# A change to a kernel

A Trainium2 kernel in raw Bass for eight cores. Each change is traced through the code before it is run; then its result is given, and at the end why.

## The inputs

The reference program's inputs, by name, type and shape, before any split over the cores:

~~~text
x: float32 [16, 128, 256]
ctx_2048: float32 [16, 128, 256]
mask_BxS2_bk0: bool [16, 128]
L0_attn_ln_g: float32 [256]
L0_attn_ln_b: float32 [256]
L0_attn_Wq: float32 [256, 256]
L0_attn_bq: float32 [256]
L0_attn_Wk: float32 [256, 256]
L0_attn_bk: float32 [256]
L0_attn_Wv: float32 [256, 256]
L0_attn_bv: float32 [256]
L0_attn_Wo: float32 [256, 256]
L0_attn_bo: float32 [256]
L0_xattn_norm_w: float32 [256]
L0_xattn_wq: float32 [256, 256]
L0_xattn_wk: float32 [256, 256]
L0_xattn_wv: float32 [256, 256]
L0_xattn_wo: float32 [256, 256]
L0_xattn_wg: float32 [256, 256]
L0_ffn_gate_w: float32 [8, 256]
L0_ffn_wd: float32 [8, 64, 256]
L0_ffn_bd: float32 [8, 64]
L0_ffn_wu: float32 [8, 256, 64]
L0_ffn_bu: float32 [8, 256]
L0_ffn_ws_d: float32 [64, 256]
L0_ffn_bs_d: float32 [64]
L0_ffn_ws_u: float32 [256, 64]
L0_ffn_bs_u: float32 [256]
~~~

## The kernel

This version passes the check below. Parts that the changes do not touch are left out, as marked.

~~~python
import concourse.bass as bass
from concourse import mybir
from contextlib import ExitStack
F32 = mybir.dt.float32
BF16 = mybir.dt.bfloat16
U8 = mybir.dt.uint8
ALU = mybir.AluOpType
ACT = mybir.ActivationFunctionType
AX = mybir.AxisListType
CORES = 8
BATCH = 16
NB = BATCH // CORES
P = 128
D = 256
KC = D // P
NH = 16
DH = D // NH
NR = 4
NJ = 2
HJ = NH // NJ
NE = 8
BD = 64
EC = NE * BD // P
HALF = KC * P
SCALE = DH ** -0.5
BIG = -1.0e30
EPS_LN = 1e-5
EPS_RMS = 1e-6
def decoder_layer(nc, x, ctx_in, mask_rows_in, mask_cols_in, cols_in, rows_in, wa_in, wo_a_in, wb_in, wdn_in,
                  wup_in, wsu_in, bsd_in, out):
    es = ExitStack()
    with es:
        def sb(name, shape, dt=F32):
            return es.enter_context(nc.sbuf_tensor(name, shape, dt))
        def sem(name):
            return es.enter_context(nc.semaphore(name))
        def each(name, shape, dt=F32):
            return [sb(f"{name}{b}", shape, dt) for b in range(NB)]
        def sems(names):
            return [[sem(f"{n}{b}") for b in range(NB)] for n in names.split()]
        identf = sb("identf", [P, P])
        identb = sb("identb", [P, P], BF16)
        ones = sb("ones", [P, P])
        warm_bf = sb("warm_bf", [P, P], BF16)
        neg_half = sb("neg_half", [P, 2])
        causal = sb("causal", [P, P], BF16)
        head_row = sb("head_row", [P, HJ, P], BF16)
        parity = sb("parity", [P, 2])
        other = sb("other", [P, 2])
        other_big = sb("other_big", [P, 2])
        expert_row = sb("expert_row", [P, EC, P], BF16)
        wa = sb("wa", [P, 3, KC, D])
        wo_a = sb("wo_a", [P, KC, D])
        wb = sb("wb", [P, 5, KC, D])
        wdn = sb("wdn", [P, KC, NE * BD + BD + NE])
        wup = sb("wup", [P, EC, D])
# ... lines 57 to 71 left out
        key_bias = sb("key_bias", [P, NB])
        mask_t = each("mask_t", [P, 2, P])
        x_in, xn, x_bo = (each(n, [P, D]) for n in ("x_in", "xn", "x_bo"))
        c_t = sb("c_t", [P, NB, KC, P])
        t1, t2, t3 = (each(n, [P, KC, P]) for n in ("t1_", "t2_", "t3_"))
        q_a, q_b = (each(n, [P, KC, 2, P]) for n in ("q_a", "q_b"))
        k_a, k_b = (each(n, [P, KC, P]) for n in ("k_a", "k_b"))
        q_m, k_m = (each(n, [P, 2, KC, P], BF16) for n in ("q_m", "k_m"))
        v_a, v_b = (each(n, [P, NH // 2, 3, DH]) for n in ("v_a", "v_b"))
        den_a = sb("den_a", [P, 3, DH])
        den_b = each("den_b", [P, 3, DH])
        nm = each("nm", [P, NJ, HJ], BF16)
        nmt = each("nmt", [P, NJ, P], BF16)
        e = each("e", [P, NR, KC, 2, P])
        rec = each("rec", [P, HALF])
        o_t = each("o_t", [P, KC, P])
        y_a, y_b, z_b, gate, x1, xr, x2, x2_b, o_out = (each(n, [P, D]) for n in (
            "y_a", "y_b", "z_b", "gate", "x1_", "xr", "x2_", "x2_b", "o_out"))
        st_x, st_a, st_b, st_c = (each(n, [P, 6]) for n in ("st_x", "st_a", "st_b", "st_c"))
        mv_x, mv_a, mv_b, mv_c = (each(n, [P, 2]) for n in ("mv_x", "mv_a", "mv_b", "mv_c"))
        ve_x, ve_b, ve_c, rs_x, rs_b, rs_c = (each(n, [P, 1]) for n in ("ve_x", "ve_b", "ve_c", "rs_x", "rs_b", "rs_c"))
        ve_a, rs_a = (each(n, [P, 2]) for n in ("ve_a", "rs_a"))
        warm = sb("warm", [P, 1])
        lg, top8, is_above, is_second, count, taken, chosen, side, comb = (
            each(n, [P, NE]) for n in "lg top8 is_above is_second count taken chosen side comb".split())
        gap, above = (each(n, [P, 1]) for n in ("gap", "above"))
        rth = each("rth", [P, 3])
        comb4 = each("comb4", [P, 1 + 3, NE], BF16)
        comb4_t = each("comb4_t", [P, P], BF16)
        h, hc = (each(n, [P, EC, P]) for n in ("h", "hc"))
        hs = each("hs", [P, P])
        S = es.enter_context(nc.psum_tensor("S", [P, NR, KC, 2, P], F32))
        GA, GB = ([es.enter_context(nc.psum_tensor(f"{n}{b}", [P, 512], F32)) for b in range(NB)] for n in ("GA", "GB"))
        (vec_ld, mask_ld, c_ld, wqk_ld, wv_ld, woa_ld, rows_ld, wkv_ld, wqg_ld, wob_ld, wdn_ld, wup_ld,
         wsu_ld, bsd_ld) = (sem(n) for n in "vec_ld mask_ld c_ld wqk_ld wv_ld woa_ld rows_ld wkv_ld wqg_ld "
                            "wob_ld wdn_ld wup_ld wsu_ld bsd_ld".split())
        x_ld, = sems("x_ld")
        out_st = sem("out_st")
        (warm_ok, fill_ok, ident_ok, pattern_ok, bias_ok, keys_ok) = (
            sem(n) for n in "warm_ok fill_ok ident_ok pattern_ok bias_ok keys_ok".split())
        (max_mm, nm_ok, mt_mm, mt_sb, s_mm, e_ok, sum_mm, att_mm, o_ok, wo_mm) = sems(
            "max_mm nm_ok mt_mm mt_sb s_mm e_ok sum_mm att_mm o_ok wo_mm")
        (vex_ok, rsx_ok, xn_ok, xbo_ok, t1_mm, t1_sb, qka_mm, qka0_sb, qka1_sb, va_mm, va_sb, em_ok, vea_ok, rsa_ok,
         xr_ok) = sems("vex_ok rsx_ok xn_ok xbo_ok t1_mm t1_sb qka_mm qka0_sb qka1_sb va_mm va_sb em_ok vea_ok rsa_ok "
                       "xr_ok")
        (kb_mm, kb_sb, vb_mm, vb_sb, den_ok, km_ok, t2_mm, t2_sb, qb_mm, qm_ok, qb0_sb, qb1_sb, gate_mm, gate_ok, veb_ok, rsb_ok,
         x2_ok, x2b_ok) = sems("kb_mm kb_sb vb_mm vb_sb den_ok km_ok t2_mm t2_sb qb_mm qm_ok qb0_sb qb1_sb gate_mm gate_ok "
                               "veb_ok rsb_ok x2_ok x2b_ok")
        (t3_mm, t3_sb, lg_mm, lg_sb, h_mm, h_ok, hs_mm, hs_ok, gap_ok, rth_ok, comb_ok, ct_mm, ct_sb, ce_mm, hc_ok,
         up_mm, vec_ok, rsc_ok, out_ok) = sems(
             "t3_mm t3_sb lg_mm lg_sb h_mm h_ok hs_mm hs_ok gap_ok rth_ok comb_ok ct_mm ct_sb ce_mm hc_ok "
             "up_mm vec_ok rsc_ok out_ok")
        def job(n, j):
            return n * NJ + j + 1
        def chunks(t):
            return t.rearrange("p (c t) -> p c t", c=KC)
        def bank(r):
            return S[:, r, :, :, :].rearrange("p c a k -> p (c a k)")
        def up_bank(b):
            return (GA[0], bank(3))[b][:, 0:D]
        def spread_bank(b):
            return (GB[0], bank(1))[b]
        def flat(t):
            return t.rearrange("p c t -> p (c t)")
        def pairs(t):
            return t.rearrange("p (h a d) -> p h a d", a=2, d=DH)
        block = es.enter_context(nc.Block())
        @block.sync
        def _(sp):
            def load(dst, src, loaded):
                sp.dma_start(dst, src).then_inc(loaded, 16)
            load(x_in[0][:, :], x[0], x_ld[0])
# ... lines 144 to 147 left out
            load(wb[:, 2:4], wb_in[:, 2:4], wkv_ld)
            load(mask_u8[:, :, :].rearrange("p b k -> p (b k)"), mask_rows_in.to_broadcast([P, NB * P]), mask_ld)
            load(maskc_u8[:, :], mask_cols_in, mask_ld)
            load(wo_a[:, :, :], wo_a_in, woa_ld)
            load(row_bc[:, :, :].rearrange("p a n -> p (a n)"), rows_in.to_broadcast([P, 3 * D]), rows_ld)
            load(wb[:, 0:2], wb_in[:, 0:2], wqg_ld)
            load(wb[:, 4], wb_in[:, 4], wob_ld)
# ... lines 155 to 163 left out
        def _(pool):
            gp = nc.gpsimd
            def rstd(b, ve, rs, ve_ok, rs_ok):
                pool.wait_ge(ve_ok[b], 1)
                gp.tensor_tensor(rs[b][:, :], ve[b][:, :], neg_half[:, 0:rs[b].shape[1]], ALU.pow).then_inc(rs_ok[b], 1)
            def residual_a(b):
                if b == 0:
                    pool.wait_ge(rows_ld, 16)
                pool.wait_ge(xn_ok[b], 1)
                gp.tensor_tensor(x_bo[b][:, :], x_in[b][:, :], row_bc[:, 0, :], ALU.add).then_inc(xbo_ok[b], 1)
            def residual_c(b):
                pool.wait_ge(x2_ok[b], 1)
                gp.tensor_tensor(x2_b[b][:, :], x2[b][:, :], row_bc[:, 1, :], ALU.add).then_inc(x2b_ok[b], 1)
            def counted_keys(b):
                if b == 0:
                    pool.wait_ge(keys_ok, 1)
                gp.tensor_tensor(den_b[b][:, 0::2, :], den_a[:, 0::2, :],
                                 counted[:, b:b + 1].unsqueeze(1).to_broadcast([P, 2, DH]), ALU.mult).then_inc(den_ok[b], 1)
            def drop_later_keys(b, j):
                pool.wait_ge(e_ok[b], job(0, j))
                weights = e[b][:, 2 * j:2 * j + 2, :, :, :].rearrange("p r c a q -> p (r c a) q")
                gp.affine_select(out=weights, in_=weights, compare_op=ALU.is_ge, fill=0.0, base=0, pattern=[[0, HJ], [1, P]],
                                 channel_multiplier=-1).then_inc(em_ok[b], 1)
            gp.memset(identf[:, :], 0.0)
            gp.memset(identb[:, :], 0.0).then_inc(ident_ok, 1)
            pool.wait_ge(ident_ok, 1)
            for ident in (identf, identb):
                last = gp.affine_select(out=ident[:, :], in_=ident[:, :], compare_op=ALU.not_equal, fill=1.0,
                                        base=0, pattern=[[-1, P]], channel_multiplier=1)
            last.then_inc(ident_ok, 1)
            gp.memset(causal[:, :], 0.0)
            gp.memset(head_row[:, :, :], 1.0).then_inc(pattern_ok, 1)
            pool.wait_ge(fill_ok, 1)
            rstd(0, ve_x, rs_x, vex_ok, rsx_ok)
            pool.wait_ge(pattern_ok, 1)
            gp.affine_select(out=causal[:, :], in_=causal[:, :], compare_op=ALU.is_ge, fill=BIG,
                             base=0, pattern=[[-1, P]], channel_multiplier=1)
            gp.affine_select(out=head_row[:, :, :], in_=head_row[:, :, :], compare_op=ALU.is_equal, fill=0.0,
                             base=0, pattern=[[1, HJ], [0, P]], channel_multiplier=-1).then_inc(pattern_ok, 1)
            rstd(1, ve_x, rs_x, vex_ok, rsx_ok)
            for b in range(NB):
                gp.memset(v_a[b][:, :, 1, :], 0.0)
                gp.memset(v_b[b][:, :, 1, :], 0.0)
                gp.memset(den_b[b][:, 1, :], 0.0).then_inc(den_ok[b], 1)
            gp.memset(expert_row[:, :, :], 0.0).then_inc(pattern_ok, 1)
            for part in range(1 + 3):
                pool.wait_ge(pattern_ok, 3 + part)
                view = expert_row[:, :, :].rearrange("e j (a b) -> e j a b", a=2)
                gp.affine_select(out=view, in_=view, compare_op=ALU.not_equal, fill=0.5, base=NE * part,
                                 pattern=[[2, EC], [1, 2], [0, BD]], channel_multiplier=-1).then_inc(pattern_ok, 1)
            drop_later_keys(0, 0)
            drop_later_keys(0, 1)
            counted_keys(0)
            counted_keys(1)
            residual_a(0)
            residual_a(1)
# ... lines 220 to 226 left out
            residual_c(1)
            rstd(0, ve_c, rs_c, vec_ok, rsc_ok)
            rstd(1, ve_c, rs_c, vec_ok, rsc_ok)
        @block.scalar
        def _(act):
            ac = nc.scalar
            act.dma_start(vecs[:, :], cols_in).then_inc(vec_ld, 16)
            act.wait_ge(fill_ok, 1)
            ac.activation(warm[:, :], neg_half[:, 0:1], ACT.Exp)
            act.wait_ge(vec_ld, 16)
            def normed_a(b):
                act.wait_ge(t1_mm[b], 1)
                ac.activation(t1[b][:, 0, :], GA[b][:, 0:P], ACT.Identity, scale=g_col[:, 0:1],
                              bias=b_col[:, 0:1]).then_inc(t1_sb[b], 1)
            def queries_keys_a(b):
                if b == 0:
                    act.wait_ge(bias_ok, 1)
                act.wait_ge(qka_mm[b], 1)
                for a in range(2):
                    ac.activation(q_a[b][:, 0, a, :], GB[b][:, 0:P], ACT.Identity, scale=parity[:, a:a + 1],
                                  bias=bq_par[:, 0, a:a + 1])
                ac.activation(k_a[b][:, 0, :], GB[b][:, P:2 * P], ACT.Identity, bias=bk_col[:, 0:1]).then_inc(qka0_sb[b], 1)
            def values_b(b):
                if b == 0:
                    act.wait_ge(keys_ok, 1)
                act.wait_ge(vb_mm[b], 1)
                ac.activation(v_b[b][:, :, 0::2, :], pairs((bank(1), GA[0])[b][:, 0:D]), ACT.Copy,
                              scale=valid[:, b:b + 1]).then_inc(vb_sb[b], 1)
            def keys_b(b):
                act.wait_ge(kb_mm[b], 1)
                ac.activation(flat(k_b[b][:, :, :]), (bank(0), GA[1])[b][:, 0:HALF], ACT.Copy).then_inc(kb_sb[b], 1)
            def turned_maxima(n, b, j):
                act.wait_ge(mt_mm[b], job(n, j))
                ac.activation(nmt[b][0:HJ, j, :], S[0:HJ, 2 * j, 0, 0, 0:P // 2].bitcast(BF16), ACT.Copy).then_inc(mt_sb[b], 1)
            def weights(n, b, j):
                act.wait_ge(s_mm[b], job(n, j))
                ac.activation(e[b][:, 2 * j:2 * j + 2, :, :, :].rearrange("p r c a q -> p (r c a q)"),
                              S[:, 2 * j:2 * j + 2, :, :, :].rearrange("p r c a q -> p (r c a q)"), ACT.Exp,
                              scale=SCALE, bias=(0.0, key_bias[:, b:b + 1])[n]).then_inc(e_ok[b], 1)
            def normed_b(b):
                act.wait_ge(t2_mm[b], 1)
                ac.activation(t2[b][:, 0, :], GA[b][:, 0:P], ACT.Copy, scale=nw_col[:, 0:1]).then_inc(t2_sb[b], 1)
            def queries_b(b):
                act.wait_ge(qb_mm[b], 1)
                for a in range(2):
                    last = ac.activation(q_m[b][:, a, 0, :], GB[b][:, 0:P], ACT.Identity,
                                         scale=parity[:, a:a + 1], bias=other[:, a:a + 1])
                last.then_inc(qm_ok[b], 1)
                for a in range(2):
                    last = ac.activation(q_b[b][:, 0, a, :], GB[b][:, 0:P], ACT.Copy, scale=parity[:, a:a + 1])
                last.then_inc(qb0_sb[b], 1)
            def gate_b(b):
                act.wait_ge(gate_mm[b], 1)
                ac.activation(gate[b][:, :], GA[b][:, 0:D], ACT.Tanh, scale=0.5).then_inc(gate_ok[b], 1)
            def share_of_two(b):
                act.wait_ge(gap_ok[b], 1)
                ac.activation(rth[b][:, 0:1], gap[b][:, :], ACT.Tanh, scale=0.5).then_inc(rth_ok[b], 1)
            def turned_x2():
                act.wait_ge(t3_mm[1], 1)
                ac.activation(t3[1][:, 0, :], GA[1][:, 0:P], ACT.Copy).then_inc(t3_sb[1], 1)
            def shared_inner(b):
                if b == 0:
                    act.wait_ge(bsd_ld, 16)
                act.wait_ge(hs_mm[b], 1)
                ac.activation(hs[b][0:BD, :], GB[b][0:BD, 0:P], ACT.Gelu, bias=bsd_col[:, :]).then_inc(hs_ok[b], 1)
            def inner(b):
                act.wait_ge(h_mm[b], 1)
                for j in range(EC):
                    last = ac.activation(h[b][:, j, :], GA[b][:, j * P:(j + 1) * P], ACT.Gelu, bias=bd_col[:, j:j + 1])
                last.then_inc(h_ok[b], 1)
            normed_a(0)
            queries_keys_a(0)
            normed_a(1)
            queries_keys_a(1)
            turned_maxima(0, 0, 0)
            turned_maxima(0, 0, 1)
            weights(0, 0, 0)
            weights(0, 0, 1)
            turned_maxima(0, 1, 0)
            turned_maxima(0, 1, 1)
            weights(0, 1, 0)
            weights(0, 1, 1)
            normed_b(0)
            keys_b(0)
            queries_b(0)
            values_b(0)
            gate_b(0)
            turned_maxima(1, 0, 0)
            keys_b(1)
            turned_maxima(1, 0, 1)
            values_b(1)
            weights(1, 0, 0)
            normed_b(1)
            weights(1, 0, 1)
            queries_b(1)
            gate_b(1)
            turned_maxima(1, 1, 0)
            turned_maxima(1, 1, 1)
            weights(1, 1, 0)
            weights(1, 1, 1)
            ac.activation(warm[:, :], neg_half[:, 0:1], ACT.Gelu)
            share_of_two(0)
            shared_inner(0)
            inner(0)
# ... lines 331 to 335 left out
        def _(dve):
            v = nc.vector
            def statistics(b, y, st, mv, ve, ve_ok, rms=False):
                v.bn_stats(st[b][:, :], y[b][:, :])
                dve.drain()
                v.bn_aggr(mv[b][:, :], st[b][:, :])
                dve.drain()
                last = v.tensor_scalar(ve[b][:, 0:1], mv[b][:, 1:2], EPS_LN, None, ALU.add)
                if rms:
                    last = v.tensor_scalar(ve[b][:, 1:2], mv[b][:, 1:2], 1.0 + EPS_RMS, EPS_RMS * EPS_LN, ALU.mult, ALU.add)
                last.then_inc(ve_ok[b], 1)
            def normed(b, dst, y, mv, rs, i=0):
                return v.tensor_scalar(dst[b][:, :], y[b][:, :], mv[b][:, 0:1], rs[b][:, i:i + 1], ALU.subtract, ALU.mult)
            def statistics_x(b):
                dve.wait_ge(x_ld[b], 16)
                statistics(b, x_in, st_x, mv_x, ve_x, vex_ok)
            def norm_x(b):
                dve.wait_ge(rsx_ok[b], 1)
                normed(b, xn, x_in, mv_x, rs_x).then_inc(xn_ok[b], 1)
            def normed_a(b):
                dve.wait_ge(t1_mm[b], 1)
                v.tensor_scalar(t1[b][:, 1, :], GB[b][:, 0:P], g_col[:, 1:2], b_col[:, 1:2], ALU.mult,
                                ALU.add).then_inc(t1_sb[b], 1)
            def queries_keys_a(b):
                dve.wait_ge(qka_mm[b], 2)
                for a in range(2):
                    v.tensor_scalar(q_a[b][:, 1, a, :], GA[b][:, 0:P], parity[:, a:a + 1], bq_par[:, 1, a:a + 1], ALU.mult, ALU.add)
                v.tensor_scalar(k_a[b][:, 1, :], GA[b][:, P:2 * P], bk_col[:, 1:2], None, ALU.add).then_inc(qka1_sb[b], 1)
            def normed_b(b):
                dve.wait_ge(t2_mm[b], 1)
                v.tensor_scalar(t2[b][:, 1, :], GB[b][:, 0:P], nw_col[:, 1:2], None, ALU.mult).then_inc(t2_sb[b], 1)
            def queries_b(b):
                dve.wait_ge(qb_mm[b], 2)
                for a in range(2):
                    last = v.tensor_scalar(q_m[b][:, a, 1, :], GA[b][:, 0:P], parity[:, a:a + 1], other[:, a:a + 1],
                                           ALU.mult, ALU.add)
                last.then_inc(qm_ok[b], 1)
                for a in range(2):
                    last = v.tensor_scalar(q_b[b][:, 1, a, :], GA[b][:, 0:P], parity[:, a:a + 1], None, ALU.mult)
                last.then_inc(qb1_sb[b], 1)
            def values_a(b):
                if b == 0:
                    dve.wait_ge(rows_ld, 16)
                dve.wait_ge(va_mm[b], 1)
                v.tensor_tensor(v_a[b][:, :, 0::2, :], pairs(GA[b][:, 0:D]), pairs(row_bc[:, 2, :]), ALU.add).then_inc(va_sb[b], 1)
            def maxima(n, b, j):
                dve.wait_ge(max_mm[b], job(n, j))
                v.tensor_reduce(nm[b][:, j, :], S[:, 2 * j:2 * j + 2, :, :, :].rearrange("p r c a k -> p (r c a) k"),
                                op=ALU.max, axis=AX.X, negate=True).then_inc(nm_ok[b], 1)
            def attended(n, b):
                dve.wait_ge(sum_mm[b], n + 1)
                v.reciprocal(rec[b][:, :], GA[b][:, 0:HALF])
                dve.drain()
                dve.wait_ge(att_mm[b], n + 1)
                v.tensor_tensor(flat(o_t[b][:, :, :]), GB[b][:, 0:HALF], rec[b][:, :], ALU.mult).then_inc(o_ok[b], 1)
            def add_a(b):
                dve.wait_ge(xbo_ok[b], 1)
                dve.wait_ge(wo_mm[b], 1)
                v.tensor_tensor(y_a[b][:, :], GB[b][:, 0:D], x_bo[b][:, :], ALU.add)
                dve.drain()
                statistics(b, y_a, st_a, mv_a, ve_a, vea_ok, rms=True)
            def norm_a(b):
                dve.wait_ge(rsa_ok[b], 1)
                normed(b, xr, y_a, mv_a, rs_a, 1).then_inc(xr_ok[b], 1)
                normed(b, x1, y_a, mv_a, rs_a, 0)
            def masked_keys_b(b):
                dve.wait_ge(kb_sb[b], 1)
                for a in range(2):
                    last = v.scalar_tensor_tensor(out=k_m[b][:, a, :, :], in0=k_b[b][:, :, :], scalar=parity[:, a:a + 1],
                                                  in1=mask_t[b][:, a, :].unsqueeze(1).to_broadcast([P, KC, P]),
                                                  op0=ALU.mult, op1=ALU.add)
                last.then_inc(km_ok[b], 1)
            def add_b(b):
                dve.wait_ge(gate_ok[b], 1)
                dve.wait_ge(wo_mm[b], 2)
                v.scalar_tensor_tensor(out=z_b[b][:, :], in0=gate[b][:, :], scalar=1.0, in1=GB[b][:, 0:D],
                                       op0=ALU.add, op1=ALU.mult)
                dve.drain()
                v.scalar_tensor_tensor(out=y_b[b][:, :], in0=z_b[b][:, :], scalar=0.5, in1=x1[b][:, :],
                                       op0=ALU.mult, op1=ALU.add)
                dve.drain()
                statistics(b, y_b, st_b, mv_b, ve_b, veb_ok)
            def norm_b(b):
                dve.wait_ge(rsb_ok[b], 1)
                normed(b, x2, y_b, mv_b, rs_b).then_inc(x2_ok[b], 1)
            def turned_x2(b):
                dve.wait_ge(t3_mm[b], 1)
                if b == 0:
                    v.tensor_copy(t3[b][:, 0, :], GA[b][:, 0:P]).then_inc(t3_sb[b], 1)
                v.tensor_copy(t3[b][:, 1, :], GB[b][:, 0:P]).then_inc(t3_sb[b], 1)
            def logits(b):
                dve.wait_ge(lg_mm[b], 1)
                v.tensor_copy(lg[b][:, :], bank(1)[:, 0:NE]).then_inc(lg_sb[b], 1)
            def router_gap(b):
                dve.drain()
                v.max(top8[b][:, :], lg[b][:, :])
                largest, second = top8[b][:, 0:1], top8[b][:, 1:2]
                dve.drain()
                v.tensor_tensor(gap[b][:, :], largest, second, ALU.subtract).then_inc(gap_ok[b], 1)
                v.tensor_scalar(is_second[b][:, :], lg[b][:, :], second, None, ALU.is_equal)
                v.tensor_tensor(above[b][:, :], largest, second, ALU.is_gt)
                v.tensor_scalar(is_above[b][:, :], lg[b][:, :], second, None, ALU.is_gt)
# ... lines 438 to 456 left out
            def turned_weights(b):
                dve.wait_ge(ct_mm[b], 1)
                v.tensor_copy(comb4_t[b][0:4 * NE, :], bank(2)[0:4 * NE, 0:P // 2].bitcast(BF16)).then_inc(ct_sb[b], 1)
                v.tensor_scalar(hs[b][BD:BD + NE, :], bank(2)[0:NE, P // 2:P // 2 + P], 0.5, None, ALU.mult).then_inc(ct_sb[b], 1)
            def weighted(b):
                dve.wait_ge(h_ok[b], 1)
                dve.wait_ge(ce_mm[b], 1)
                for half in range(2):
                    v.tensor_tensor(flat(hc[b][:, 2 * half:2 * half + 2, :]), flat(h[b][:, 2 * half:2 * half + 2, :]),
                                    spread_bank(b)[:, 2 * half * P:(2 * half + 2) * P], ALU.mult).then_inc(hc_ok[b], 1)
            def statistics_c(b):
                dve.wait_ge(up_mm[b], 1)
                statistics(b, [up_bank(0), up_bank(1)], st_c, mv_c, ve_c, vec_ok)
            def norm_c(b):
                dve.wait_ge(rsc_ok[b], 1)
                normed(b, o_out, [up_bank(0), up_bank(1)], mv_c, rs_c).then_inc(out_ok[b], 1)
            def masks():
# ... lines 474 to 477 left out
                dve.drain()
                v.tensor_reduce(mask_any[:, :], mask_f[:, :, :], op=ALU.max, axis=AX.X)
                dve.drain()
                v.tensor_scalar(none_valid[:, :], mask_any[:, :], -1.0, 1.0, ALU.mult, ALU.add)
# ... lines 482 to 485 left out
                dve.drain()
                v.tensor_scalar(key_bias[:, :], counted[:, :], -BIG, BIG, ALU.mult, ALU.add).then_inc(keys_ok, 1)
                for b in range(NB):
                    for a in range(2):
                        v.tensor_scalar(mask_t[b][:, a, :], mask_f[:, b, :], other_big[:, a:a + 1], None, ALU.mult)
                dve.drain()
            v.memset(warm_bf[:, :], 1.0).then_inc(warm_ok, 1)
            v.memset(neg_half[:, :], -0.5)
            v.memset(ones[:, :], 1.0)
            v.memset(den_a[:, 0::2, :], 1.0)
            v.memset(den_a[:, 1, :], 0.0)
            for b in range(NB):
                v.memset(nmt[b][:, :, :], 0.0)
                v.memset(comb4_t[b][:, :], 0.0)
                last = v.memset(hs[b][:, :], 0.0)
            last.then_inc(fill_ok, 1)
            dve.wait_ge(ident_ok, 2)
            v.reduce_sum(parity[:, :], identf[:, :].rearrange("p (r a d) -> p a r d", a=2, d=DH), axis=AX.XY)
            statistics_x(0)
            norm_x(0)
            v.tensor_scalar(other[:, :], parity[:, :], -1.0, 1.0, ALU.mult, ALU.add)
            dve.wait_ge(vec_ld, 16)
            for k in range(KC):
                last = v.tensor_scalar(bq_par[:, k, :], parity[:, :], bq_col[:, k:k + 1], None, ALU.mult)
            last.then_inc(bias_ok, 1)
            normed_a(0)
            statistics_x(1)
# ... lines 513 to 562 left out
        def _(pe):
            mm = nc.tensor.matmul
            def project_t(dst, w, src, m):
                for k in range(KC):
                    last = mm(dst, w[:, k, m * P:(m + 1) * P], src[:, k, :], start=(k == 0), stop=(k == KC - 1))
                return last
            def project(dst, src, w):
                for k in range(KC):
                    last = mm(dst, src[:, k, :], w[:, k, :], start=(k == 0), stop=(k == KC - 1))
                return last
            def turn(banks, src):
                for k, dst in enumerate(banks):
                    last = nc.tensor.transpose(dst[:, 0:P], src[:, k * P:(k + 1) * P], identf[:, :])
                return last
            def high(t):
                return t.bitcast(BF16)[:, 1::2]
            def keep_clock(r, n):
                for _ in range(n):
                    mm(bank(r).rearrange("p (n k) -> p n k", k=P), warm_bf[:, :],
                       warm_bf[:, :].unsqueeze(1).to_broadcast([P, 4, P]), start=True, stop=True)
            def turn_x(b):
                pe.wait_ge(xn_ok[b], 1)
                turn((GA[b], GB[b]), xn[b]).then_inc(t1_mm[b], 1)
            def query_key_a(b, c):
                pe.wait_ge(t1_sb[b], 2)
                if b == 0:
                    pe.wait_ge(wqk_ld, 16)
                dst = (GB, GA)[c][b]
                project_t(dst[:, 0:P], wa[:, 0], t1[b], c)
                project_t(dst[:, P:2 * P], wa[:, 1], t1[b], c).then_inc(qka_mm[b], 1)
            def value_a(b):
                pe.wait_ge(qka1_sb[b], 1)
                if b == 0:
                    pe.wait_ge(wv_ld, 16)
                project(GA[b][:, 0:D], t1[b], wa[:, 2]).then_inc(va_mm[b], 1)
            def maxima_a(b, j):
                if j == 0:
                    if b == 0:
                        pe.wait_ge(pattern_ok, 2)
                    pe.wait_ge(qka0_sb[b], 1)
                    pe.wait_ge(qka1_sb[b], 1)
                if b == 1:
                    pe.wait_ge(e_ok[0], job(0, j))
                for r in (2 * j, 2 * j + 1):
                    mm(S[:, r, :, :, :].rearrange("p c a k -> p (c a) k"), identb[:, :],
                       causal[:, :].unsqueeze(1).to_broadcast([P, 4, P]), start=True, stop=False, skip_group_check=True)
                for c in range(KC):
                    for a in range(2):
                        for r in (2 * j, 2 * j + 1):
                            g = slice(32 * r, 32 * r + 32)
                            last = mm(S[:, r, c, a, :], high(q_a[b][g, c, a, :]), high(k_a[b][g, c, :]),
                                      start=False, stop=True, skip_group_check=True)
                last.then_inc(max_mm[b], 1)
            def turn_maxima(n, b, j):
                pe.wait_ge(nm_ok[b], job(n, j))
                nc.tensor.transpose(S[0:HJ, 2 * j, 0, 0, 0:P // 2].bitcast(BF16), nm[b][:, j, :], identb[:, :]).then_inc(mt_mm[b], 1)
            def scores(n, b, j):
                q, k = ((q_a, k_a), (q_b, k_b))[n]
                if n == 1:
                    pe.wait_ge(qb0_sb[b], 1)
                    pe.wait_ge(qb1_sb[b], 1)
                pe.wait_ge(mt_sb[b], job(n, j))
                for i, r in enumerate((2 * j, 2 * j + 1)):
                    for c in range(KC):
                        for a in range(2):
                            mm(S[:, r, c, a, :], head_row[:, 4 * i + 2 * c + a, :], nmt[b][:, j, :],
                               start=(c == 0 and a == 0), stop=False, skip_group_check=True)
                for c in range(KC):
                    for r in (2 * j, 2 * j + 1):
                        g = slice(32 * r, 32 * r + 32)
                        last = mm(S[:, r, c, :, :], k[b][g, c, :], q[b][g, c, :, :], start=False, stop=True,
                                  skip_group_check=True)
                last.then_inc(s_mm[b], 1)
            def attend(n, b):
                v_, den = ((v_a, den_a), (v_b, den_b[b]))[n]
                for a in range(2):
                    for r in range(NR):
                        last = mm(chunks(GA[b][32 * r:32 * r + 32, 0:HALF]), den[:, a:a + 2, :].rearrange("p a d -> p (a d)"),
                                  e[b][:, r, :, a, :], start=(a == 0), stop=(a == 1))
                last.then_inc(sum_mm[b], 1)
                for c in range(KC):
                    for a in range(2):
                        for r in range(NR):
                            last = mm(GB[b][32 * r:32 * r + 32, c * P:(c + 1) * P],
                                      v_[b][:, NR * c + r, a:a + 2, :].rearrange("p a d -> p (a d)"), e[b][:, r, c, a, :],
                                      start=(a == 0), stop=(a == 1))
                last.then_inc(att_mm[b], 1)
            def attend_a(b):
                pe.wait_ge(em_ok[b], NJ)
                pe.wait_ge(den_ok[b], 1)
                pe.wait_ge(va_sb[b], 1)
                attend(0, b)
            def out_a(b):
                pe.wait_ge(o_ok[b], 1)
                project(GB[b][:, 0:D], o_t[b], wo_a).then_inc(wo_mm[b], 1)
            def key_b(b):
                if b == 0:
                    pe.wait_ge(wkv_ld, 16)
                    pe.wait_ge(c_ld, 16)
                    pe.wait_ge(e_ok[1], job(0, 0))
                else:
                    pe.wait_ge(o_ok[1], 1)
                for c in range(KC):
                    last = project_t((bank(0), GA[1])[b][:, c * P:(c + 1) * P], wb[:, 2], c_t[:, b], c)
                last.then_inc(kb_mm[b], 1)
            def value_b(b):
                if b == 1:
                    pe.wait_ge(gate_ok[0], 1)
                project((bank(1), GA[0])[b][:, 0:D], c_t[:, b], wb[:, 3]).then_inc(vb_mm[b], 1)
            def turn_xr(b):
                if b == 1:
                    pe.wait_ge(kb_sb[1], 1)
                pe.wait_ge(xr_ok[b], 1)
                turn((GA[b], GB[b]), xr[b]).then_inc(t2_mm[b], 1)
            def query_b(b):
                if b == 0:
                    pe.wait_ge(wqg_ld, 16)
                pe.wait_ge(t2_sb[b], 2)
                for c, dst in enumerate((GB[b], GA[b])):
                    project_t(dst[:, 0:P], wb[:, 0], t2[b], c).then_inc(qb_mm[b], 1)
            def gate_b(b):
                pe.wait_ge(qb1_sb[b], 1)
                project(GA[b][:, 0:D], t2[b], wb[:, 1]).then_inc(gate_mm[b], 1)
            def maxima_b(b, j):
                if j == 0:
                    pe.wait_ge(qm_ok[b], 2)
                    pe.wait_ge(km_ok[b], 1)
                    if b == 0:
                        pe.wait_ge(kb_sb[0], 1)
                        pe.wait_ge(vb_sb[0], 1)
                pe.wait_ge(e_ok[1 - b], job(b, j))
                for c in range(KC):
                    for a in range(2):
                        for r in (2 * j, 2 * j + 1):
                            g = slice(32 * r, 32 * r + 32)
                            last = mm(S[:, r, c, a, :], q_m[b][g, a, c, :], k_m[b][g, a, c, :], start=True, stop=True,
                                      skip_group_check=True)
                last.then_inc(max_mm[b], 1)
            def attend_b(b):
                pe.wait_ge(e_ok[b], job(1, NJ - 1))
                pe.wait_ge(den_ok[b], 2)
                pe.wait_ge(gate_ok[b], 1)
                if b == 0:
                    pe.wait_ge(vb_sb[1], 1)
                attend(1, b)
            def out_b(b):
                if b == 0:
                    pe.wait_ge(wob_ld, 16)
                pe.wait_ge(o_ok[b], 2)
                project(GB[b][:, 0:D], o_t[b], wb[:, 4]).then_inc(wo_mm[b], 1)
            def turn_x2(b):
                pe.wait_ge(x2_ok[b], 1)
                turn((GA[b], GB[b]), x2[b]).then_inc(t3_mm[b], 1)
            def logits(b):
                if b == 0:
                    pe.wait_ge(wdn_ld, 16)
                else:
                    pe.wait_ge(lg_sb[0], 1)
                pe.wait_ge(t3_sb[b], 2)
                project(bank(1)[:, 0:NE], t3[b], wdn[:, :, NE * BD + BD:]).then_inc(lg_mm[b], 1)
            def down(b, part):
                for j in part:
                    for k in range(KC):
                        last = mm(GA[b][:, j * P:(j + 1) * P], wdn[:, k, j * P:(j + 1) * P], t3[b][:, k, :],
                                  start=(k == 0), stop=(k == KC - 1))
                if j == EC - 1:
                    last.then_inc(h_mm[b], 1)
            def shared_down(b):
                for k in range(KC):
                    last = mm(GB[b][0:BD, 0:P], wdn[:, k, NE * BD:NE * BD + BD], t3[b][:, k, :],
                              start=(k == 0), stop=(k == KC - 1))
                last.then_inc(hs_mm[b], 1)
            def turn_comb(b):
                if b == 0:
                    pe.wait_ge(e_ok[1], job(1, 1))
                else:
                    pe.wait_ge(ct_sb[0], 2)
                pe.wait_ge(comb_ok[b], 1)
                nc.tensor.transpose(bank(2)[0:NE, P // 2:P // 2 + P], comb[b][:, :], identf[:, :])
                nc.tensor.transpose(bank(2)[0:4 * NE, 0:P // 2].bitcast(BF16), comb4[b][:, :, :].rearrange("p a e -> p (a e)"),
                                    identb[:, :]).then_inc(ct_mm[b], 1)
            def spread(b):
                if b == 0:
                    pe.wait_ge(pattern_ok, 7)
                if b == 0:
                    pe.wait_ge(hs_ok[0], 1)
                pe.wait_ge(ct_sb[b], 1)
                for j in range(EC):
                    last = mm(spread_bank(b)[:, j * P:(j + 1) * P], expert_row[:, j, :], comb4_t[b][:, :], start=True, stop=True)
                last.then_inc(ce_mm[b], 1)
            def up_shared(b):
                if b == 0:
                    pe.wait_ge(wsu_ld, 16)
                pe.wait_ge(ct_sb[b], 2)
                pe.wait_ge(hs_ok[b], 1)
                mm(up_bank(b), hs[b][:, :], wsu[:, :], start=False, stop=False)
            def residual_c(b):
                pe.wait_ge(x2b_ok[b], 1)
                if b == 0:
                    pe.wait_ge(h_ok[0], 1)
                mm(up_bank(b), identf[:, :], x2_b[b][:, :], start=True, stop=False)
            def up(b, j):
                if b == 0:
                    pe.wait_ge(wup_ld, 16)
                pe.wait_ge(hc_ok[b], j // 2 + 1)
                last = mm(up_bank(b), hc[b][:, j, :], wup[:, j, :], start=False, stop=(j == EC - 1))
                if j == EC - 1:
                    last.then_inc(up_mm[b], 1)
            pe.wait_ge(warm_ok, 1)
            keep_clock(3, 10)
            pe.wait_ge(ident_ok, 2)
            turn_x(0)
            keep_clock(3, 2)
            query_key_a(0, 0)
            query_key_a(0, 1)
            turn_x(1)
            query_key_a(1, 0)
            maxima_a(0, 0)
            query_key_a(1, 1)
            maxima_a(0, 1)
            value_a(0)
            turn_maxima(0, 0, 0)
            value_a(1)
            scores(0, 0, 0)
            turn_maxima(0, 0, 1)
            keep_clock(3, 2)
            scores(0, 0, 1)
            maxima_a(1, 0)
            maxima_a(1, 1)
            turn_maxima(0, 1, 0)
            attend_a(0)
            scores(0, 1, 0)
            turn_maxima(0, 1, 1)
            out_a(0)
            scores(0, 1, 1)
            key_b(0)
            turn_xr(0)
            value_b(0)
            query_b(0)
            attend_a(1)
            maxima_b(0, 0)
            maxima_b(0, 1)
            gate_b(0)
            out_a(1)
            turn_maxima(1, 0, 0)
            key_b(1)
            scores(1, 0, 0)
            turn_maxima(1, 0, 1)
            value_b(1)
            turn_xr(1)
            scores(1, 0, 1)
            query_b(1)
            attend_b(0)
            maxima_b(1, 0)
            maxima_b(1, 1)
            gate_b(1)
            turn_maxima(1, 1, 0)
            keep_clock(1, 2)
            scores(1, 1, 0)
            out_b(0)
            turn_maxima(1, 1, 1)
            keep_clock(3, 2)
            scores(1, 1, 1)
            pe.wait_ge(e_ok[1], job(1, 0))
            keep_clock(0, 2)
            turn_x2(0)
            keep_clock(0, 2)
            logits(0)
            attend_b(1)
            shared_down(0)
            down(0, (0, 1))
            out_b(1)
            down(0, (2, 3))
            turn_comb(0)
            keep_clock(0, 6)
            spread(0)
            residual_c(0)
# ... lines 840 to 854 left out
def kernel(x, ctx_2048, mask_BxS2_bk0, L0_attn_ln_g, L0_attn_ln_b, L0_attn_Wq, L0_attn_bq, L0_attn_Wk,
# ... lines 856 to 861 left out
    A = np.asarray
    def k_rows(*ws):
        w = np.concatenate(ws, axis=1)
        return w.reshape(-1, P, w.shape[1]).transpose(1, 0, 2)
    def matrices(*ws):
        return np.stack([k_rows(w) for w in ws], axis=1)
    def columns(*vs):
        return np.concatenate([A(v).reshape(-1, P) for v in vs]).T
    wd, wu, mask = A(L0_ffn_wd), A(L0_ffn_wu), A(mask_BxS2_bk0)
    split = [
        ("x", A(x).reshape(CORES, NB, P, D)),
        ("ctx", A(ctx_2048).reshape(CORES, NB, P, KC, P).transpose(0, 4, 1, 3, 2)),
        ("mask_rows", mask.reshape(CORES, 1, NB * P)),
        ("mask_cols", mask.reshape(CORES, NB, P).transpose(0, 2, 1)),
    ]
# ... lines 877 to 889 left out
    for name, a in split + repeated:
        own = [np.ascontiguousarray(part) for part in a] if name in dict(split) else [np.ascontiguousarray(a)] * CORES
        for in_map, part in zip(in_maps, own):
            in_map[f"in_{name}"] = part
        args.append(nc.dram_tensor(f"in_{name}", own[0].shape, mybir.dt.from_np(own[0].dtype), kind="ExternalInput").ap())
    out = nc.dram_tensor("out", (NB, P, D), F32, kind="ExternalOutput").ap()
# ... lines 896 to 899 left out
~~~

## The check

Each version is built for the chip and then run in the instruction-level simulator with its race detector on. The run must end, and the outputs must be finite and agree with the reference within bounds. A version can fail by a data race, a semaphore race, a deadlock, NaN or inf, wrong values, a read of memory that it has not written, or a refusal by the build. The simulator fills memory that was never written with NaN and refuses most reads of bytes that still belong to an earlier tile.

## Change 1, to the kernel above

~~~diff
--- before.py
+++ after.py
@@ -18,6 +18,7 @@
 NR = 4
 NJ = 2
 HJ = NH // NJ
+HP = HJ // 2
 NE = 8
 BD = 64
 EC = NE * BD // P
@@ -44,7 +45,7 @@
         warm_bf = sb("warm_bf", [P, P], BF16)
         neg_half = sb("neg_half", [P, 2])
         causal = sb("causal", [P, P], BF16)
-        head_row = sb("head_row", [P, HJ, P], BF16)
+        head_row = sb("head_row", [P, HP, P], BF16)
         parity = sb("parity", [P, 2])
         other = sb("other", [P, 2])
         other_big = sb("other_big", [P, 2])
@@ -80,7 +81,7 @@
         v_a, v_b = (each(n, [P, NH // 2, 3, DH]) for n in ("v_a", "v_b"))
         den_a = sb("den_a", [P, 3, DH])
         den_b = each("den_b", [P, 3, DH])
-        nm = each("nm", [P, NJ, HJ], BF16)
+        nm = each("nm", [P, NJ, 2, 32], BF16)
         nmt = each("nmt", [P, NJ, P], BF16)
         e = each("e", [P, NR, KC, 2, P])
         rec = each("rec", [P, HALF])
@@ -131,6 +132,8 @@
             return (GA[0], bank(3))[b][:, 0:D]
         def spread_bank(b):
             return (GB[0], bank(1))[b]
+        def turned(b):
+            return GB[b][0:64, 0:P // 2].bitcast(BF16)
         def flat(t):
             return t.rearrange("p c t -> p (c t)")
         def pairs(t):
@@ -192,22 +195,25 @@
                                         base=0, pattern=[[-1, P]], channel_multiplier=1)
             last.then_inc(ident_ok, 1)
             gp.memset(causal[:, :], 0.0)
-            gp.memset(head_row[:, :, :], 1.0).then_inc(pattern_ok, 1)
+            gp.memset(head_row[:, :, :], 0.0).then_inc(pattern_ok, 1)
             pool.wait_ge(fill_ok, 1)
             rstd(0, ve_x, rs_x, vex_ok, rsx_ok)
             pool.wait_ge(pattern_ok, 1)
             gp.affine_select(out=causal[:, :], in_=causal[:, :], compare_op=ALU.is_ge, fill=BIG,
                              base=0, pattern=[[-1, P]], channel_multiplier=1)
-            gp.affine_select(out=head_row[:, :, :], in_=head_row[:, :, :], compare_op=ALU.is_equal, fill=0.0,
-                             base=0, pattern=[[1, HJ], [0, P]], channel_multiplier=-1).then_inc(pattern_ok, 1)
+            gp.affine_select(out=head_row[:, :, :], in_=head_row[:, :, :], compare_op=ALU.not_equal, fill=1.0,
+                             base=0, pattern=[[1, HP], [0, P]], channel_multiplier=-1).then_inc(pattern_ok, 1)
             rstd(1, ve_x, rs_x, vex_ok, rsx_ok)
+            pool.wait_ge(pattern_ok, 2)
+            gp.affine_select(out=head_row[:, :, :], in_=head_row[:, :, :], compare_op=ALU.not_equal, fill=1.0,
+                             base=32, pattern=[[1, HP], [0, P]], channel_multiplier=-1).then_inc(pattern_ok, 1)
             for b in range(NB):
                 gp.memset(v_a[b][:, :, 1, :], 0.0)
                 gp.memset(v_b[b][:, :, 1, :], 0.0)
                 gp.memset(den_b[b][:, 1, :], 0.0).then_inc(den_ok[b], 1)
             gp.memset(expert_row[:, :, :], 0.0).then_inc(pattern_ok, 1)
             for part in range(1 + 3):
-                pool.wait_ge(pattern_ok, 3 + part)
+                pool.wait_ge(pattern_ok, 4 + part)
                 view = expert_row[:, :, :].rearrange("e j (a b) -> e j a b", a=2)
                 gp.affine_select(out=view, in_=view, compare_op=ALU.not_equal, fill=0.5, base=NE * part,
                                  pattern=[[2, EC], [1, 2], [0, BD]], channel_multiplier=-1).then_inc(pattern_ok, 1)
@@ -257,7 +263,7 @@
                 ac.activation(flat(k_b[b][:, :, :]), (bank(0), GA[1])[b][:, 0:HALF], ACT.Copy).then_inc(kb_sb[b], 1)
             def turned_maxima(n, b, j):
                 act.wait_ge(mt_mm[b], job(n, j))
-                ac.activation(nmt[b][0:HJ, j, :], S[0:HJ, 2 * j, 0, 0, 0:P // 2].bitcast(BF16), ACT.Copy).then_inc(mt_sb[b], 1)
+                ac.activation(nmt[b][0:64, j, :], turned(b), ACT.Copy).then_inc(mt_sb[b], 1)
             def weights(n, b, j):
                 act.wait_ge(s_mm[b], job(n, j))
                 ac.activation(e[b][:, 2 * j:2 * j + 2, :, :, :].rearrange("p r c a q -> p (r c a q)"),
@@ -380,7 +386,7 @@
                 v.tensor_tensor(v_a[b][:, :, 0::2, :], pairs(GA[b][:, 0:D]), pairs(row_bc[:, 2, :]), ALU.add).then_inc(va_sb[b], 1)
             def maxima(n, b, j):
                 dve.wait_ge(max_mm[b], job(n, j))
-                v.tensor_reduce(nm[b][:, j, :], S[:, 2 * j:2 * j + 2, :, :, :].rearrange("p r c a k -> p (r c a) k"),
+                v.tensor_reduce(nm[b][:, j, :, 0:HP], S[:, 2 * j:2 * j + 2, :, :, :].rearrange("p r c a k -> p r (c a) k"),
                                 op=ALU.max, axis=AX.X, negate=True).then_inc(nm_ok[b], 1)
             def attended(n, b):
                 dve.wait_ge(sum_mm[b], n + 1)
@@ -495,7 +501,7 @@
             v.memset(den_a[:, 0::2, :], 1.0)
             v.memset(den_a[:, 1, :], 0.0)
             for b in range(NB):
-                v.memset(nmt[b][:, :, :], 0.0)
+                v.memset(nm[b][:, :, :, :], 0.0)
                 v.memset(comb4_t[b][:, :], 0.0)
                 last = v.memset(hs[b][:, :], 0.0)
             last.then_inc(fill_ok, 1)
@@ -615,22 +621,28 @@
                 last.then_inc(max_mm[b], 1)
             def turn_maxima(n, b, j):
                 pe.wait_ge(nm_ok[b], job(n, j))
-                nc.tensor.transpose(S[0:HJ, 2 * j, 0, 0, 0:P // 2].bitcast(BF16), nm[b][:, j, :], identb[:, :]).then_inc(mt_mm[b], 1)
+                if n == 1:
+                    pe.wait_ge(qb0_sb[b], 1)
+                nc.tensor.transpose(turned(b), nm[b][:, j, :, :].rearrange("p i h -> p (i h)"),
+                                    identb[:, :]).then_inc(mt_mm[b], 1)
             def scores(n, b, j):
                 q, k = ((q_a, k_a), (q_b, k_b))[n]
+                pe.wait_ge(nm_ok[b], job(n, j))
                 if n == 1:
                     pe.wait_ge(qb0_sb[b], 1)
                     pe.wait_ge(qb1_sb[b], 1)
-                pe.wait_ge(mt_sb[b], job(n, j))
-                for i, r in enumerate((2 * j, 2 * j + 1)):
-                    for c in range(KC):
-                        for a in range(2):
-                            mm(S[:, r, c, a, :], head_row[:, 4 * i + 2 * c + a, :], nmt[b][:, j, :],
-                               start=(c == 0 and a == 0), stop=False, skip_group_check=True)
                 for c in range(KC):
                     for r in (2 * j, 2 * j + 1):
                         g = slice(32 * r, 32 * r + 32)
-                        last = mm(S[:, r, c, :, :], k[b][g, c, :], q[b][g, c, :, :], start=False, stop=True,
+                        mm(S[:, r, c, :, :], k[b][g, c, :], q[b][g, c, :, :], start=(c == 0), stop=False,
+                           skip_group_check=True)
+                pe.wait_ge(mt_sb[b], job(n, j))
+                if n == 0 and b == 0 and j == 0:
+                    pe.wait_ge(pattern_ok, 3)
+                for h in range(HP):
+                    for i, r in enumerate((2 * j, 2 * j + 1)):
+                        g = slice(32 * i, 32 * i + 32)
+                        last = mm(S[:, r, h // 2, h % 2, :], head_row[g, h, :], nmt[b][g, j, :], start=False, stop=True,
                                   skip_group_check=True)
                 last.then_inc(s_mm[b], 1)
             def attend(n, b):
@@ -743,7 +755,7 @@
                                     identb[:, :]).then_inc(ct_mm[b], 1)
             def spread(b):
                 if b == 0:
-                    pe.wait_ge(pattern_ok, 7)
+                    pe.wait_ge(pattern_ok, 8)
                 if b == 0:
                     pe.wait_ge(hs_ok[0], 1)
                 pe.wait_ge(ct_sb[b], 1)
@@ -782,16 +794,15 @@
             maxima_a(0, 1)
             value_a(0)
             turn_maxima(0, 0, 0)
-            value_a(1)
             scores(0, 0, 0)
             turn_maxima(0, 0, 1)
-            keep_clock(3, 2)
             scores(0, 0, 1)
+            value_a(1)
             maxima_a(1, 0)
             maxima_a(1, 1)
             turn_maxima(0, 1, 0)
+            scores(0, 1, 0)
             attend_a(0)
-            scores(0, 1, 0)
             turn_maxima(0, 1, 1)
             out_a(0)
             scores(0, 1, 1)
@@ -805,23 +816,21 @@
             gate_b(0)
             out_a(1)
             turn_maxima(1, 0, 0)
-            key_b(1)
             scores(1, 0, 0)
             turn_maxima(1, 0, 1)
+            scores(1, 0, 1)
+            key_b(1)
+            turn_xr(1)
             value_b(1)
-            turn_xr(1)
-            scores(1, 0, 1)
             query_b(1)
             attend_b(0)
             maxima_b(1, 0)
             maxima_b(1, 1)
             gate_b(1)
             turn_maxima(1, 1, 0)
-            keep_clock(1, 2)
             scores(1, 1, 0)
             out_b(0)
             turn_maxima(1, 1, 1)
-            keep_clock(3, 2)
             scores(1, 1, 1)
             pe.wait_ge(e_ok[1], job(1, 0))
             keep_clock(0, 2)
~~~

### Trace

1. The diff, in order.
- `HP = 4`; `head_row` shrinks to [128, 4, 128]; `nm` grows to [P, 2, 2, 32] bf16.
- `turned(b)` names partitions 0-63 of bank `GB[b]`, first 64 fp32 words read as bf16.
- Pool: `head_row` starts at 0.0 and gets ones by two selects (base 0, base 32); `pattern_ok` gains one increment, and the expert waits become `4 + part`.
- ACT `turned_maxima` reads `turned(b)` and writes `nmt[b][0:64, j]`.
- DVE `maxima` writes `nm[b][:, j, :, 0:HP]`; the memset moves from `nmt` to `nm`.
- PE `turn_maxima` writes `turned(b)`, with a `qb0_sb` wait for n=1. `scores` puts the key products first, then K=32 `head_row` products; it gains an `nm_ok` wait and a `pattern_ok` 3 wait. `spread` waits for 8.
- PE order: `value_a(1)` goes after `scores(0, 0, 1)`; `scores(0, 1, 0)` before `attend_a(0)`; `key_b(1)`, `turn_xr(1)`, `value_b(1)` after `scores(1, 0, 1)`; four `keep_clock` calls go. No hunk touches the list of calls on ACT.

2. Does the Pool pattern come out right? The select value is base + h - p. Base 0 gives a one at p = h, base 32 at p = 32 + h, for h = 0..3; all else stays 0. Increments: memset 1, first select 2, second select 3 (after a wait for 2), expert memset 4, expert selects 5, 6, 7, 8 behind waits 4, 5, 6, 7. `spread` needs 8 and PE needs 3 before its first use. The counts agree.

3. Are the bytes of `nm` and `nmt` written? The reduce views S as [P, 2, 4, 128] and writes [P, 2, 4] into columns 0-3 of each 32. The other 28 columns are zero from `v.memset(nm[b][:, :, :, :], 0.0)`, earlier on DVE with the drained statistics in between. The transpose gives 64 partitions by 128; ACT copies all 64 to `nmt[b][0:64]`, and the products read only `[g]` with g = 0:32 or 32:64. Partitions 64-127 have no reader. The output has 128 bf16 elements in aligned pairs, and ScalarE may read bf16 from PSUM, as the Trainium skill's PSUM page states. This closes.

4. Is `GB[b]` free for the transpose? For (0, 0, 0), `maxima_a(0, 0)` already waited for `qka0_sb[0]`, the last ACT read, and `query_key_a` waited for `t1_sb` 2, covering the DVE read. For (0, 0, 1), the preceding `scores` waited for `mt_sb[0]` 1. For (0, 1, 0), `qka0_sb[1]` was awaited. `attend_a(0)` overwrites `GB[0]` after `mt_sb[0]` 2 was met. For n=1, b=0, the explicit `qb0_sb[0]` wait covers ACT's last read, and `query_b(0)` waited for both `t2_sb` increments. These uses close.

5. Are the `scores` flags sound? For c=0 the key product starts the bank and writes 256 columns; c=1 does not start and meets clear bits, so it overwrites. The head products then add. Bank 2j was last read by the DVE maxima, and the new `nm_ok` wait covers that read. Head h lands in S[:, r, h // 2, h % 2], matching the (c a) order of the reduce. The arithmetic is right.

6. Do different row tiles write one bank? For j=0, i equals r, so tile 0 writes bank 0 and tile 1 writes bank 1 throughout. For j=1 the key products use g = 64:96 into bank 2 and 96:128 into bank 3, while the head products use g = 0:32 into bank 2 and 32:64 into bank 3. The PSUM page of the Trainium skill says that different row tiles must not access one bank at once and that software must separate them. Between them stands only `pe.wait_ge(mt_sb[b], job(n, j))`, a wait on a copy of an earlier transpose, which does not prove that the key products have drained. This is a possible bank conflict, depending on timing and on whether the simulator models row tiles. It stays open.

7. Does the first pass progress? ACT runs `turned_maxima(0, 0, 0)`, `turned_maxima(0, 0, 1)`, then both weights. PE issues turn, scores waiting for `mt_sb[0]` 1, turn, scores waiting for 2. On ACT's side nothing else stands between, so there is no cycle with ACT. The DVE order of `values_a(1)` against `maxima(0, 0, 1)` lies in left-out lines and is not guessed. For b=1, turn and scores again precede each matching ACT call.

8. Does the second pass progress? ACT's printed order is:
`turned_maxima(1, 0, 0)`, `keys_b(1)`, `turned_maxima(1, 0, 1)`, `values_b(1)`, `weights(1, 0, 0)`.
The new PE order is:
`turn_maxima(1, 0, 0)`, `scores(1, 0, 0)`, `turn_maxima(1, 0, 1)`, `scores(1, 0, 1)`, `key_b(1)`.
Values of `mt_sb[0]`: 1 and 2 come from n=0, and 3 from `turned_maxima(1, 0, 0)`. `scores(1, 0, 0)` waits for job(1, 0) = 3 and passes. PE then turns j=1 (`mt_mm[0]` reaches 4), issues the key products of `scores(1, 0, 1)` and waits for `mt_sb[0]` job(1, 1) = 4.

9. Who gives the fourth increment? Only `turned_maxima(1, 0, 1)` on ACT. In front of it is `keys_b(1)`, which begins with `act.wait_ge(kb_mm[1], 1)`. The only increment of `kb_mm[1]` is `last.then_inc(kb_mm[b], 1)` in `key_b(1)`, now behind `scores(1, 0, 1)` on PE. PE waits for ACT's copy and ACT waits for PE's keys. Before the change `key_b(1)` stood in front of `scores(1, 0, 0)`, so the increment arrived. Could another engine break the cycle? `mt_sb[0]` and `kb_mm[1]` have no other printed producers, and each queue issues its waits in program order. The cycle holds on every schedule.

10. Remaining moves, briefly. `value_b(1)` behind `turn_xr(1)` still waits for `gate_ok[0]`, and ACT's `values_b(1)` would also stand before `normed_b(1)`, so that order is harmless. `weights(1, 0, 0)` is queued behind `values_b(1)`, whose `vb_mm[1]` also comes only after the blocked `scores(1, 0, 1)`. Removing `keep_clock` takes no wait with it.

11. Weighing: the cycle in step 9 is certain. The row-tile conflict of step 6 would come earlier in time but is only possible. The forecast is that the run stops with PE waiting for `mt_sb[0]` at 4 and ACT waiting for `kb_mm[1]` at 1.

Verdict before the run: it deadlocks (chance of passing: 2 in 100).

### Result

The version failed with a data race.

~~~text
PsumBankConflict: PSUM bank conflict (core 0): PE WRITE(S) and the earlier PE WRITE(S) both use PSUM bank 2, partitions 0-31, and nothing orders them: the earlier instruction is PE instruction #71 and engine PE is only synchronized with PE instructions through #68. PSUM collision: two Tensor Engine matmuls from different row tiles (stationary operands at SBUF partitions 64 and 0, tiling mode 32x128) write the same PSUM bank quadrant (partitions 0-127 and 0-127) without ordering. The PE array runs different row tiles of one tiling mode concurrently; on trn2 this is NRT error 1004 (PSUM_COLLISION) at 4 or more fp32 columns per matmul and silently wrong sums at 1-2 columns.
Prior Instruction I-610 :  PE Matmult out=[dt.float32@S_set+1280:[[2048, 128], [1, 256]]] in=[dt.float32@q_a0_set+33024:[[512, 32], [1, 256]], dt.float32@k_a0_set+16512:[[256, 32], [1, 128]]] start_tensor_calc=False stop_tensor_calc=False tile_size=(32, 128) tile_position=(64, 0) 
Current Instruction I-613 :  PE Matmult wait:S[mt_sb0]>=2 out=[dt.float32@S_set+1024:[[2048, 128], [1, 128]]] in=[dt.bfloat16@nmt0_set+128:[[256, 32], [1, 128]], dt.bfloat16@head_row_set:[[512, 32], [1, 128]]] start_tensor_calc=False stop_tensor_calc=True tile_size=(32, 128) tile_position=(0, 0) 
~~~

## Trying a fix

Step 6 found it: in `scores(0, 0, 1)` instruction I-610 uses row tile 64 and I-613 row tile 0, both on bank 2. Head products need row tile `32 * r`, with `nmt` and `head_row` there. Step 9's cycle needs `keys_b(1)` moved.

~~~diff
--- before.py
+++ after.py
@@ -205,7 +205,8 @@
                              base=0, pattern=[[1, HP], [0, P]], channel_multiplier=-1).then_inc(pattern_ok, 1)
             rstd(1, ve_x, rs_x, vex_ok, rsx_ok)
-            pool.wait_ge(pattern_ok, 2)
-            gp.affine_select(out=head_row[:, :, :], in_=head_row[:, :, :], compare_op=ALU.not_equal, fill=1.0,
-                             base=32, pattern=[[1, HP], [0, P]], channel_multiplier=-1).then_inc(pattern_ok, 1)
+            for r in range(1, NR):
+                pool.wait_ge(pattern_ok, 1 + r)
+                gp.affine_select(out=head_row[:, :, :], in_=head_row[:, :, :], compare_op=ALU.not_equal, fill=1.0,
+                                 base=32 * r, pattern=[[1, HP], [0, P]], channel_multiplier=-1).then_inc(pattern_ok, 1)
             for b in range(NB):
                 gp.memset(v_a[b][:, :, 1, :], 0.0)
@@ -214,5 +215,5 @@
             gp.memset(expert_row[:, :, :], 0.0).then_inc(pattern_ok, 1)
             for part in range(1 + 3):
-                pool.wait_ge(pattern_ok, 4 + part)
+                pool.wait_ge(pattern_ok, 6 + part)
                 view = expert_row[:, :, :].rearrange("e j (a b) -> e j a b", a=2)
                 gp.affine_select(out=view, in_=view, compare_op=ALU.not_equal, fill=0.5, base=NE * part,
@@ -264,5 +265,5 @@
             def turned_maxima(n, b, j):
                 act.wait_ge(mt_mm[b], job(n, j))
-                ac.activation(nmt[b][0:64, j, :], turned(b), ACT.Copy).then_inc(mt_sb[b], 1)
+                ac.activation(nmt[b][64 * j:64 * j + 64, j, :], turned(b), ACT.Copy).then_inc(mt_sb[b], 1)
             def weights(n, b, j):
                 act.wait_ge(s_mm[b], job(n, j))
@@ -319,6 +320,6 @@
             gate_b(0)
             turned_maxima(1, 0, 0)
+            turned_maxima(1, 0, 1)
             keys_b(1)
-            turned_maxima(1, 0, 1)
             values_b(1)
             weights(1, 0, 0)
@@ -639,8 +640,8 @@
                 pe.wait_ge(mt_sb[b], job(n, j))
                 if n == 0 and b == 0 and j == 0:
-                    pe.wait_ge(pattern_ok, 3)
+                    pe.wait_ge(pattern_ok, 5)
                 for h in range(HP):
-                    for i, r in enumerate((2 * j, 2 * j + 1)):
-                        g = slice(32 * i, 32 * i + 32)
+                    for r in (2 * j, 2 * j + 1):
+                        g = slice(32 * r, 32 * r + 32)
                         last = mm(S[:, r, h // 2, h % 2, :], head_row[g, h, :], nmt[b][g, j, :], start=False, stop=True,
                                   skip_group_check=True)
@@ -756,5 +757,5 @@
             def spread(b):
                 if b == 0:
-                    pe.wait_ge(pattern_ok, 8)
+                    pe.wait_ge(pattern_ok, 10)
                 if b == 0:
                     pe.wait_ge(hs_ok[0], 1)
~~~

Every K=32 product into bank r now uses row tile r. The four `head_row` selects end at count 5, the expert selects at 10. ACT makes the fourth `mt_sb[0]` increment before it waits for `kb_mm[1]`, which opens the cycle. The new risks are the ACT copy from partitions 0-63 to 64-127 and a left-out DVE order that conflicts with the moved PE calls. Both look small beside the closed faults. Chance of passing: 82 in 100.

The patched version passed the check.

The run confirms that row tile `32 * r` for the head products, with `keys_b(1)` moved, passes the check; the patched version was not run on a chip. The patch cures both faults and keeps the key products first and the 32-row head products. It gives up only the early place of `keys_b(1)` on ACT and adds two Pool selects in front of the first head products. No hunk was tested alone.

## Why change 1 failed

The rule that decides is stated by the message and by the Trainium skill's PSUM page: matmuls from different row tiles of one tiling mode may not write one PSUM bank quadrant unless software orders them. A wait on a copy of an earlier transpose does not order the key products issued after that transpose. Before the change the head products used all 128 rows, and the key products kept one row tile per bank.

The second fault has its own rule: engines that run their calls in program order must not each wait for a count that the other issues behind its own wait.

A chip is exposed too: error 1004 at 4 or more columns, here 128 and 256, if the two overlap. Whether the copy's delay separates them is not run.

The trace in hindsight. Step 11 went wrong: "would come earlier in time but is only possible". Step 6 had the exact pair of tiles, the bank and the insufficient wait, then left it open "depending on timing and on whether the simulator models row tiles". The check asks whether anything orders the two writes, not whether they overlap. `scores(0, 0, 1)` is reached in the first pass, long before `scores(1, 0, 1)`, so the conflict had to rank first. Step 1 also miscounts: the diff removes three `keep_clock` calls, not four, which does not bear on the fault.

The cycle of steps 8 and 9 recounts correctly. It is a second fault, which no run showed, because the conflict stopped the first run and the patched version lacks it: ACT there calls `turned_maxima(1, 0, 1)` before `keys_b(1)`.

To carry over. When a full-height matmul that accumulates into a PSUM bank is cut to 32 rows, compare its operands' start partition with that of every other 32-row matmul into that bank. If they differ, find a wait on the earlier matmul or on one issued after it, since matmuls complete in program order, or an explicit drain between the two; a wait on work issued before it does not order it.
